# A change to a kernel

A Trainium2 kernel in raw Bass. Each change is traced through the code before it is run; then its result is given, and at the end why.

## The inputs

From the reference program:

~~~python
kernel_name = 'mk_flamingo_gated_d1_seqx_r8_82ab09'
~~~

The reference program's inputs, by name, type and shape:

~~~text
x: float32 [8, 128, 256]
ctx_2048: float32 [8, 128, 256]
g_xattn: float32 [1]
g_ffn: float32 [1]
L0_xattn_Wq: float32 [128, 128]
L0_xattn_bq: float32 [128]
L0_xattn_Wk: float32 [128, 128]
L0_xattn_bk: float32 [128]
L0_xattn_Wv: float32 [128, 128]
L0_xattn_bv: float32 [128]
L0_xattn_Wo: float32 [128, 128]
L0_xattn_bo: float32 [128]
L0_ffn_w_router: float32 [256, 32]
L0_ffn_corr_bias: float32 [32]
L0_ffn_gate_w: float32 [32, 256, 176]
L0_ffn_up_w: float32 [32, 256, 176]
L0_ffn_down_w: float32 [32, 176, 256]
L0_ffn_sh_gate_w: float32 [256, 352]
L0_ffn_sh_up_w: float32 [256, 352]
L0_ffn_sh_down_w: float32 [352, 256]
~~~

## The kernel

This version passes the check below. Parts that the changes do not touch are left out, as marked.

~~~python
from contextlib import ExitStack
import concourse.bass as bass
from concourse import mybir
F32 = mybir.dt.float32
F16 = mybir.dt.float16
I32 = mybir.dt.int32
U32 = mybir.dt.uint32
ALU = mybir.AluOpType
ACT = mybir.ActivationFunctionType
AXX = mybir.AxisListType.X
B, C, T = 8, 128, 256
NH, KC = 16, 8
NG, NJ = 4, 4
NE, M = 32, 176
MH = M // 2
KT = T // 128
GROUPS, TOPG, TOPK = 8, 4, 6
# ... lines 18 to 24 left out
CAP = N + 128
SPARE = NE * CAP
NB = (N * TOPK + NE * 127) // 128
PAY = T + 1 + NE
WB = 4
WR = 8
# ... lines 31 to 39 stand in the diff
TURNS = ["A0", "A1", "B0", "WO", "A2", "RK", "B1", "PROJ", "A3", "B2", "A4", "B3", "XT", "A5", "B4",
         "QS", "KS", "A6", "A7", "B5", "LG", "NMT", "B6", "B7"]
USES = [len(TURNS[s::RING]) for s in range(RING)]
# ... lines 43 to 46 left out
def build(nc, x, ctx_in, g_xattn, g_ffn, Wq, bq, Wk, bk, Wv, bv, Wo, bo, w_router, corr_bias,
          gate_w, up_w, down_w, sh_gate_w, sh_up_w, sh_down_w, out):
    with ExitStack() as stack:
        def sb(name, shape, dt=F32):
            return stack.enter_context(nc.sbuf_tensor(name, shape, dt))
        def sem(name):
            return stack.enter_context(nc.semaphore(name))
        ident = sb("ident", [128, 128])
        zeros = sb("zeros", [128, 128])
# ... lines 56 to 94 left out
        ring_w = wide[:, 0:WR * WX // 2].bitcast(F16)
# ... lines 96 to 125 left out
        number = counts[:, 2 * NE + 2:2 * NE + 3 + B]
        full = counts[:, 2 * NE + 3 + B:].rearrange("p (e k) -> p e k", k=8)
        dp = sb("dp", [128, 3, NE])
        place = sb("place", [128, 2, TOPK], U32)
        pad_place = sb("pad_place", [128, NE], U32)
# ... lines 131 to 138 stand in the diff
        draw = sb("draw", [MH, 2, 2, T])
        pk = sb("pk", [128, 2, WX], F16)
        W = pk[:, :, 0:WW].rearrange("p b (k a m) -> p b k a m", k=KT, a=2)
        D = pk[0:MH, :, WW:WX].rearrange("p b (c a n) -> p b c a n", c=2, a=2)
# ... lines 143 to 150 left out
        bxT = sb("bxT", [128, 2, 2, KT, 128], F16)
        bsg = sb("bsg", [128, 2, M])
# ... lines 153 to 159 stand in the diff
        ps = stack.enter_context(nc.psum_tensor("ps", [128, 8, 512], F32))
        def ring(job):
            s = slot(job)
            return ps[:, 2 * s:2 * s + 2, :].rearrange("p a b -> p (a b)")
        def od(par):
            return ps[:, 6 + par, :]
# ... lines 166 to 201 left out
        w_scaled = sem("w_scaled")
        w_hi = sem("w_hi")
        w_lo = sem("w_lo")
# ... lines 205 to 219 left out
        tb_step = sem("tb_step")
        table_filled = sem("table_filled")
# ... lines 222 to 228 stand in the diff
        bxT_done = sem("bxT_done")
        bgu_done = sem("bgu_done")
        bsilu_done = sem("bsilu_done")
        bh_done = sem("bh_done")
        bhT_filled = sem("bhT_filled")
        bhT_done = sem("bhT_done")
        by_filled = sem("by_filled")
        by_done = sem("by_done")
        added = [sem("added0"), sem("added1")]
        sums_in = sem("sums_in")
        tail_sum = sem("tail_sum")
# ... lines 240 to 246 stand in the diff
        block = stack.enter_context(nc.Block())
        def wait_filled(eng, job, n):
# ... lines 249 to 253 left out
            def step(instruction):
                done[0] += 1
                assert done[0] <= count
                instruction.then_inc(semaphore, 1)
                eng.wait_ge(semaphore, base + done[0])
# ... lines 259 to 279 left out
        def since(b, k):
            return not isinstance(b, int) or b >= k
# ... lines 282 to 292 left out
        def _(sp):
            for i, w in enumerate((Wq, Wk, Wv, Wo)):
                sp.dma_start(wnat[:, i, :], w).then_inc(consts_in, 16)
            for i, v in enumerate((bq, bk, bv, bo)):
                sp.dma_start(bias[:, i:i + 1], v.rearrange("(p a) -> p a", a=1)).then_inc(consts_in, 16)
            sp.dma_start(ctxb[:, :, :], ctx_in.rearrange("b p t -> p b t")).then_inc(ctx_in_s, 16)
            for i, v in enumerate((g_xattn, g_ffn)):
                sp.dma_start(gates[:, i:i + 1], v.partition_broadcast(128)).then_inc(consts_in, 16)
            sp.dma_start(wr[:, :, :], w_router.rearrange("(k p) e -> p k e", p=128)).then_inc(consts_in, 16)
            sp.dma_start(corr[:, :], corr_bias.partition_broadcast(128)).then_inc(consts_in, 16)
            def load_expert(par, gate, up, down):
                sp.dma_start(wraw[:, par, :, 0, :], gate.rearrange("(k p) m -> p k m", p=128)).then_inc(w_in[par], 16)
                sp.dma_start(wraw[:, par, :, 1, :], up.rearrange("(k p) m -> p k m", p=128)).then_inc(w_in[par], 16)
                sp.dma_start(draw[:, par, :, :], down.rearrange("(c p) n -> p c n", p=MH)).then_inc(w_in[par], 16)
            for e in range(2):
                load_expert(e, gate_w[e], up_w[e], down_w[e])
            sp.wait_ge(acc_done, B)
            for total in SUM:
                sp.dma_start(total[0:N].rearrange("(b p) t -> p b t", p=128), acc[:, :, :]).then_inc(zeroed, 16)
            sp.dma_start(SUM[1][N:N + 128], acc[:, 0, :]).then_inc(zeroed, 16)
            def period(kind, n):
                if kind >= B:
                    return
                for i in range(4):
                    r = n * 4 + i
                    sp.wait_ge(w_lo, r * 2 + 2)
                    if kind < B - 1 or i < 2:
                        load_expert(i % 2, gate_w[r + 2], up_w[r + 2], down_w[r + 2])
                    else:
                        cols = slice((i - 2) * M, (i - 1) * M)
                        load_expert(i % 2, sh_gate_w[:, cols], sh_up_w[:, cols], sh_down_w[cols, :])
                    if kind > 0 or i > 0:
                        sp.wait_ge(stored, r * 16)
                    sp.dma_start(PACK[r], pk[:, i % 2, :]).then_inc(stored, 16)
            periods(sp, period)
# ... lines 328 to 343 stand in the diff
                sp.wait_ge(added[i], 16 * ((NB + 1 - i) // 2))
                sp.dma_start((acc, acc1)[i][:, :, :], SUM[i][0:N].rearrange("(b p) t -> p b t", p=128)).then_inc(sums_in, 16)
            for b in range(B):
                sp.wait_ge(out_ready, b + 1)
                sp.dma_start(out[b], xs[:, b, :]).then_inc(out_done, 16)
            sp.wait_ge(out_done, 16 * B)
        @block.gpsimd
        def _(pool):
            pool.sem_inc(send_tick, 1)
            pool.wait_ge(memsets, 1)
            nc.gpsimd.affine_select(out=ident[:, :], in_=zeros[:, :], compare_op=ALU.not_equal, fill=1.0, base=0,
                                    pattern=[[-1, 128]], channel_multiplier=1).then_inc(pool_setup, 1)
            nc.gpsimd.affine_select(out=ob[:, 0:NG], in_=zeros[:, 0:NG], compare_op=ALU.not_equal, fill=1.0,
                                    base=-ROW, pattern=[[-32, NG]], channel_multiplier=1).then_inc(pool_setup, 1)
            nc.gpsimd.affine_select(out=tri[:, :], in_=zeros[:, :], compare_op=ALU.is_ge, fill=1.0, base=0,
# ... lines 359 to 367 left out
            def split_low(p):
                pool.wait_ge(split_hi, p + 1)
                nc.gpsimd.tensor_tensor(qkl[:, :, :], qk32[:, :, :], qkh[:, :, :], ALU.subtract).then_inc(split_lo, 1)
            def mask_v(par):
                for s in range(KT):
                    for J in range(NJ):
                        cols = slice(KC * J, KC * J + KC)
                        nc.gpsimd.tensor_tensor(
                            vM[:, par, s, J, :].rearrange("p (g c) -> p g c", c=32)[:, :, cols],
                            v32[:, s, :].rearrange("p (g c) -> p g c", c=32)[:, :, cols],
                            zeros[:, :].rearrange("p (g c) -> p g c", c=32)[:, :, cols], ALU.add).then_inc(v_masked, 1)
            def place_ctx(b):
                nc.gpsimd.tensor_tensor(ctxv[:, 0:128], ctxb[:, b, 0:128], zeros[:, :], ALU.add).then_inc(ctx_placed, 1)
                nc.gpsimd.tensor_tensor(ctxv[:, 128:T], ctxb[:, b, 128:T], zeros[:, :], ALU.add).then_inc(ctx_placed, 1)
# ... lines 382 to 384 left out
            nc.gpsimd.dma_start(XS[SPARE:SPARE + 128], filling[:, :]).then_inc(sent[0], 16)
            nc.gpsimd.dma_start(SUM[0][N:N + 128, 0:T], filling[:, 0:T]).then_inc(sent[1], 16)
# ... lines 387 to 404 stand in the diff
                par = kind % 2
                packs = kind < B
                if has(kind, "PROJ"):
                    if kind == 0:
                        pool.wait_ge(proj0_filled, 1)
                    else:
# ... lines 411 to 421 stand in the diff
                    nc.gpsimd.tensor_tensor(xT[:, c, :, 1, :], xT32[:, :, :], xT[:, c, :, 0, :], ALU.subtract)\
                        .then_inc(xT_lo, 1)
                if has(kind, "PROJ"):
                    wait_emptied(pool, "PROJ", n)
# ... lines 426 to 443 stand in the diff
            periods(pool, period)
            send(B - 1, (B - 1) % 2)
            pool.wait_ge(tb_step, 1)
            for e in range(NE):
                nc.gpsimd.indirect_dma_start(XS, bass.IndirectOffsetOnAxis(ap=pad_place[:, e:e + 1], axis=0),
                                             filling[:, :], None).then_inc(pads_sent, 16)
            def add_block(b, j):
# ... lines 451 to 453 left out
                pool.wait_ge(by_done, b + 1)
                pool.wait_ge(bid_done, b + 1)
                if since(b, 2):
                    pool.wait_ge(added[buf], (b - buf) * 8)
                pool.wait_ge(add_tick, b)
                nc.gpsimd.tensor_tensor(tick[:, 1:2], zeros[:, 0:1], zeros[:, 0:1], ALU.add).then_inc(add_tick, 1)
                nc.gpsimd.indirect_dma_start(SUM[buf], bass.IndirectOffsetOnAxis(ap=bid[:, j:j + 1], axis=0),
                                             by[:, j, :], None, compute_op=ALU.add).then_inc(added[buf], 16)
# ... lines 462 to 465 left out
        def _(act):
# ... lines 467 to 499 left out
            evacuate_qkv(ring("A1"), qkv0_ready, True)
# ... lines 501 to 507 left out
            def scale_weights(r, par):
                act.wait_ge(w_in[par], (r - par) * 24 + 48)
                act.activation(wraw[:, par, :, :, :], wraw[:, par, :, :, :], ACT.Copy, scale=WS).then_inc(w_scaled, 1)
                act.activation(draw[:, par, :, :], draw[:, par, :, :], ACT.Copy, scale=WS).then_inc(w_scaled, 1)
            def period(kind, n):
# ... lines 513 to 519 stand in the diff
                        continue
                    if job[0] == "B":
                        exps(int(job[1]), n - 1, n, kind)
                    elif job == "WO":
# ... lines 524 to 527 left out
                    elif job == "PROJ":
# ... lines 529 to 532 left out
                    elif job == "XT":
# ... lines 534 to 541 left out
                    elif job == "QS":
# ... lines 543 to 546 left out
                    elif job == "KS":
# ... lines 548 to 552 left out
                        if kind >= 1:
                            wait_filled(act, "A7", n - 1)
                        mask_k(1 - par)
                    elif job == "LG":
# ... lines 557 to 565 stand in the diff
                if not fresh:
                    act.wait_ge(y_done, i - 1)
                act.activation(hT[:, buf, 0, :, :], ps[0:MH, 2 + buf, 0:256].rearrange("p (c t) -> p c t", c=2),
# ... lines 569 to 575 left out
                if i >= 1:
                    high(i - 1, 1 - buf, i < 3)
            high(2 * B - 1, 1)
# ... lines 579 to 591 stand in the diff
                act.activation(bxT[:, buf, :, :, :],
                               ps[:, 6 + buf, :].bitcast(F16)[:, 0:512].rearrange("p (a k t) -> p a k t", a=2, k=KT),
                               ACT.Copy).then_inc(bxT_done, 1)
            def step(b, j):
                buf = j % 2
                fetch(b + WB - 1, (j + WB - 1) % WB)
                keep_xT(b + 1, 1 - buf)
                if until(b):
                    act.wait_ge(bgu_done, b + 1)
                    if since(b, 2):
                        act.wait_ge(bh_done, b - 1)
                    act.activation(bsg[:, buf, :], ps[:, buf, 0:M], ACT.Silu, scale=1.0 / WS).then_inc(bsilu_done, 1)
                if since(b, 1) and until(b - 1):
                    act.wait_ge(bhT_filled, b)
                    if since(b, 3):
                        act.wait_ge(by_filled, b - 1)
                    act.activation(bhT[:, 1 - buf, 0, :, :], ps[0:MH, 3 - buf, 0:256].rearrange("p (c t) -> p c t", c=2),
                                   ACT.Copy).then_inc(bhT_hi, 1)
# ... lines 610 to 612 left out
            act.wait_ge(table_ready, 1)
# ... lines 614 to 618 left out
        def _(pe):
# ... lines 620 to 625 left out
            for i in range(4):
                last = pe.transpose(ring("A0")[:, 128 * i:128 * i + 128], wnat[:, i, :], ident[:, :])
            last.then_inc(wt_filled, 1)
            def project(dst, par, b, semaphore):
                pe.matmul(dst[:, 0:T], wT[:, 0, :], xnb[:, par, :], start=True, stop=True)
                pe.matmul(dst[:, T:2 * T], wT[:, 1, :], ctxb[:, b, :], start=True, stop=True)
                for s in range(KT):
                    last = pe.matmul(dst[:, 512 + 128 * s:640 + 128 * s], ctxv[:, 128 * s:128 * s + 128], wT[:, 2, :],
                                     start=True, stop=True)
                last.then_inc(semaphore, 1)
            def stack_rows(dst, side, semaphore):
                for J in range(NJ):
                    cols = slice(T * J, T * J + T)
                    pe.matmul(dst[:, cols], pick[:, 2 * side, J, :, :, :].rearrange("p g r c -> p (g r c)"),
                              qkh[:, side, :], start=True, stop=False)
                    last = pe.matmul(dst[:, cols], pick[:, 2 * side + 1, J, :, :, :].rearrange("p g r c -> p (g r c)"),
                                     qkl[:, side, :], start=False, stop=True)
                last.then_inc(semaphore, 1)
# ... lines 644 to 647 left out
            project(ring("A1"), 0, 0, proj0_filled)
# ... lines 649 to 653 left out
            def scores_max(u, n, par):
# ... lines 655 to 657 left out
                for half in range(2):
                    last = pe.matmul(ring(f"A{u}")[:, 512 * half:512 * half + 512],
# ... lines 660 to 662 left out
                last.then_inc(filled[slot(f"A{u}")], 1)
            def scores_exp(u, n, par):
# ... lines 665 to 668 left out
                for half in range(2):
                    last = pe.matmul(ring(f"B{u}")[:, 512 * half:512 * half + 512],
# ... lines 671 to 673 left out
                last.then_inc(filled[slot(f"B{u}")], 1)
            def weigh(u, n, kind, par):
# ... lines 676 to 682 left out
                for g in range(NG):
# ... lines 684 to 686 left out
                    last = pe.matmul(od(par)[rows, T:2 * T], onesM[:, J, rows], Pb[:, u % NP, g, :],
                                     start=False, stop=(u == 7), skip_group_check=True, tile_position=(0, 32 * g))
                last.then_inc(p_used, 1)
# ... lines 690 to 694 left out
            def period(kind, n):
                par = kind % 2
                for job in TURNS:
# ... lines 698 to 717 left out
                    elif job == "XT":
                        pe.wait_ge(rs_step, 5 * (n - 1))
                        for k in range(KT):
                            last = pe.transpose(ring(job)[:, 128 * k:128 * k + 128],
                                                xn2[:, 128 * k:128 * k + 128], ident[:, :])
                        last.then_inc(filled[s], 1)
# ... lines 724 to 728 left out
                    elif job == "LG":
                        pe.wait_ge(xT_ready, n - 1)
                        for k in range(KT):
                            last = pe.matmul(ring(job)[:, 0:NE], xT32[:, k, :], wr[:, k, :], start=(k == 0),
                                             stop=(k == KT - 1))
                        last.then_inc(filled[s], 1)
                    elif job == "NMT":
                        wait_emptied(pe, "A7", n)
                        for tc in range(KT):
                            for J in range(NJ):
                                last = pe.transpose(ring(job)[:, T * J + 128 * tc:T * J + 128 * tc + 128],
                                                    nmx[:, tc, J, :, :].rearrange("p g c -> p (g c)"), ident[:, :])
                        last.then_inc(filled[s], 1)
                if has(kind, "B7"):
                    weigh(7, n, kind, 1 - par)
            periods(pe, period)
            def gate_up(i, k, par, fresh):
# ... lines 746 to 749 left out
                for kt in range(KT):
                    for a, w in ((0, 0), (0, 1), (1, 0)):
                        last = pe.matmul(ps[:, buf, 0:2 * M], xT[:, k, kt, a, :], W[:, par, kt, w, :],
                                         start=(n == 0), stop=(n == 5))
                        n += 1
                last.then_inc(gu_done, 1)
            def turn(i, buf, fresh):
# ... lines 757 to 759 left out
                for c in range(2):
                    last = pe.transpose(ps[0:MH, 2 + buf, 128 * c:128 * c + 128], h[:, buf, MH * c:MH * c + MH],
                                        ident[:, :])
                last.then_inc(hT_filled, 1)
            def down(i, buf, par, fresh):
# ... lines 765 to 768 left out
                for c in range(2):
                    for a, w in ((0, 0), (0, 1), (1, 0)):
                        last = pe.matmul(ps[:, 4 + buf, 0:T], hT[:, buf, a, c, :], D[:, par, c, w, :],
                                         start=(n == 0), stop=(n == 5))
                        n += 1
                last.then_inc(y_done, 1)
            pe.wait_ge(xT_lo, B)
            for job in ("WO", "XT", "LG"):
                wait_emptied(pe, job, B + 1)
            for i in range(2 * B + 2):
                if i < 2 * B:
                    pe.wait_ge(w_lo, 2 * (NE + i // B + 1))
# ... lines 781 to 785 left out
                if i == RANK_AT:
                    pe.wait_ge(o_step, 3 * B)
                    rank(B - 1, od(0), rank7_filled)
                if i == COUNT_AT:
                    pe.wait_ge(dp_step, DISPATCH_STEPS * B + 1)
                    pe.matmul(od(1)[:, 0:NE], ones16[:, :], emsum[:, :], start=True, stop=True)\
# ... lines 792 to 799 stand in the diff
                if not until(b):
# ... lines 801 to 808 stand in the diff
                                        ident16[:, :])
                last.then_inc(bxT_filled, 1)
# ... lines 811 to 825 stand in the diff
                            last = pe.matmul(ps[:, buf, 0:2 * M], bxT[:, buf, a, k, :],
                                             ring_w[:, bass.ds(place_0 + (2 * k + w) * 2 * M, 2 * M)],
                                             start=(n == 0), stop=(n == 5))
                            n += 1
# ... lines 830 to 845 stand in the diff
                            last = pe.matmul(ps[:, 4 + buf, 0:T], bhT[:, buf, a, c, :],
                                             ring_w[0:MH, bass.ds(place_2 + (WW + (2 * c + w) * T), T)],
                                             start=(n == 0), stop=(n == 5))
                            n += 1
                    last.then_inc(by_filled, 1)
            pe.wait_ge(acc_done, 3 * B)
            pe.wait_ge(table_ready, 1)
# ... lines 853 to 856 left out
        def _(dve):
            dve.memset(zeros[:, :], 0.0).then_inc(memsets, 1)
# ... lines 859 to 864 left out
            dve.memset(pk[64:128, :, WW:WX], 0.0).then_inc(memsets, 1)
            dve.memset(delta[:, :, :], 0.0).then_inc(memsets, 1)
            dve.memset(table[:, 0:2, PLACE_AT], 0).then_inc(memsets, 1)
            dve.wait_ge(memsets, 13)
            dve.memset(delta[:, 0, 0:NE - 1], float(WX)).then_inc(memsets, 1)
# ... lines 870 to 883 stand in the diff
            dve.tensor_copy(tri16[:, :], tri[:, :])
            dve.tensor_copy(ident16[:, :], ident[:, :])
            dve.tensor_copy(counts[:, :], counting[:, :]).then_inc(setup_done, 1)
            dve.wait_ge(setup_done, 1)
            dve.tensor_copy(filling[:, T:T + 1], number[:, B:B + 1])
# ... lines 889 to 901 left out
            dve.tensor_scalar(ve[:, :], mv[:, :, 1], EPS, None, ALU.add).then_inc(ln1, 1)
            dve.wait_ge(ln1_act, 2)
            step = link(dve, ln1, 2 * B + 1, 4)
            step(dve.tensor_tensor(r1[:, :], r0[:, :], r0[:, :], ALU.mult))
            step(dve.tensor_tensor(r2[:, :], r1[:, :], ve[:, :], ALU.mult))
            step(dve.tensor_scalar(r3[:, :], r2[:, :], -0.5, 1.5, ALU.mult, ALU.add))
            step(dve.tensor_tensor(rstd[:, :, 0], r3[:, :], r0[:, :], ALU.mult))
            def norm_x(b, par):
                dve.tensor_scalar(xnb[:, par, :], xs[:, b, :], mv[:, b, 0:1], rstd[:, b, 0:1], ALU.subtract, ALU.mult)\
# ... lines 911 to 923 left out
            def stack_maxima(n, par, kind):
# ... lines 925 to 927 left out
                dve.tensor_tensor(q2S[:, :, :], ring("NMT").rearrange("p (j t) -> p j t", j=NJ), qS[:, par, :, :],
                                  ALU.add).then_inc(emptied[slot("NMT")], 1)
# ... lines 930 to 933 left out
            def keep_keys(n, par, kind):
                if kind > 0:
                    wait_filled(dve, "B7", n)
# ... lines 937 to 943 left out
            def residual(n):
                c = n - 2
                wait_filled(dve, "WO", n)
                step = link(dve, x1_step, 5 * c, 5)
                dve.tensor_scalar(wo_t[:, :], ring("WO")[:, 0:T], bias[:, 3:4], tg[:, 0:1], ALU.add, ALU.mult)\
                   .then_inc(emptied[slot("WO")], 1)
                wait_emptied(dve, "WO", n)
# ... lines 951 to 957 left out
            def norm_x1(n, kind):
                c = n - 2
                dve.wait_ge(rs_act, 2 * c + 2)
                if kind > 2:
                    wait_filled(dve, "XT", n - 1)
# ... lines 963 to 968 left out
            def fill_row(n, par):
# ... lines 970 to 973 left out
                step(dve.tensor_copy(pay[:, par, T:T + 1], number[:, bass.ds(c, 1)]))
                step(dve.tensor_copy(pay16[par][:, 0:T], xn2[:, :]))
                step(dve.tensor_tensor(pay16[par][:, T:2 * T], xn2[:, :], pay16[par][:, 0:T], ALU.subtract))
            def route(n, par):
# ... lines 978 to 981 left out
                def row(i, w=NE):
                    return rt[:, i, 0:w]
                step(dve.tensor_scalar(row(0), el[:, :], 1.0, None, ALU.add))
                step(dve.reciprocal(row(1), row(0)))
                step(dve.tensor_tensor(row(2), row(1), corr[:, :], ALU.add))
                q = row(2).rearrange("p (g q) -> p g q", q=NQ)
                pair = q.rearrange("p g (a b) -> p g a b", b=2)
                hi, lo = row(3, 16), row(4, 16)
# ... lines 990 to 992 left out
                step(dve.tensor_tensor(row(5, 8), hv[:, :, 0], hv[:, :, 1], ALU.max))
                step(dve.tensor_tensor(row(6, 8), hv[:, :, 0], hv[:, :, 1], ALU.min))
                step(dve.tensor_tensor(row(7, 8), lv[:, :, 0], lv[:, :, 1], ALU.max))
                step(dve.tensor_tensor(row(8, 8), row(6, 8), row(7, 8), ALU.max))
                step(dve.tensor_tensor(row(9, 8), row(5, 8), row(8, 8), ALU.add))
                def best(values, width, count, r):
                    dve.tensor_copy(row(r + 1, 8), values[:, 0:8])
                    step(dve.max(row(r, 8), values))
                    kth = row(r, 8)[:, count - 1:count]
                    step(dve.tensor_scalar(row(r + 1, width), values, kth, None, ALU.is_gt))
                    step(dve.tensor_reduce(row(r + 2, 1), row(r + 1, width), AXX, ALU.add))
                    step(dve.tensor_scalar(row(r + 3, width), values, kth, None, ALU.is_equal))
                    step(dve.tensor_tensor_scan(row(r + 4, width), ones[:, 0:width], row(r + 3, width), row(r + 2, 1),
                                                ALU.mult, ALU.add))
                    step(dve.scalar_tensor_tensor(out=row(r + 5, width), in0=row(r + 4, width), scalar=float(count),
                                                  in1=row(r + 3, width), op0=ALU.is_le, op1=ALU.mult))
                    step(dve.tensor_tensor(row(r, width), row(r + 5, width), row(r + 1, width), ALU.add))
                    return row(r, width)
                gm = best(row(9, 8), 8, TOPG, 10)
                gmb = gm.unsqueeze(2).to_broadcast([128, GROUPS, NQ])
                step(dve.tensor_tensor(row(16).rearrange("p (g q) -> p g q", q=NQ), q, gmb, ALU.mult))
                step(dve.tensor_scalar(row(9, 8), gm, -1.0, 3.0e38, ALU.add, ALU.mult))
                step(dve.tensor_tensor(row(17).rearrange("p (g q) -> p g q", q=NQ),
                                       row(16).rearrange("p (g q) -> p g q", q=NQ),
                                       row(9, 8).unsqueeze(2).to_broadcast([128, GROUPS, NQ]), ALU.add))
                em = best(row(17), NE, TOPK, 18)
                step(dve.scalar_tensor_tensor(out=pay[:, par, T + 1:PAY], in0=em, scalar=1.0 / WS, in1=row(1),
                                              op0=ALU.mult, op1=ALU.mult))
                step(dve.tensor_copy(em16[:, :], em))
            def dispatch(c, par):
                step = link(dve, dp_step, DISPATCH_STEPS * c + 1, DISPATCH_STEPS)
                step(dve.tensor_tensor(dp[:, 1, :], dp[:, 0, :], em16[:, :], ALU.mult))
                dve.tensor_copy(dp[:, 2, 8:16], dp[:, 1, 0:8])
# ... lines 1026 to 1031 stand in the diff
                    if kind > 0:
                        wait_filled(dve, "PROJ", n - 1)
                    norm_x(n + 1, 1 - par)
                for u in range(8):
                    if has(kind, f"A{u}"):
                        maxima(u, n, kind)
                    if u == 1 and has(kind, "WO"):
                        residual(n)
                    if u == 2 and has(kind, "RK"):
                        wait_filled(dve, "RK", n)
                        dve.tensor_tensor(dp[:, 0, :], ring("RK")[:, 0:NE], first_row, ALU.add)\
# ... lines 1043 to 1052 stand in the diff
                        split(n + 1)
# ... lines 1054 to 1061 stand in the diff
                    norm_o(n, 1 - par)
            periods(dve, period)
            def low(i, buf):
                dve.wait_ge(hT_hi, i + 1)
                dve.tensor_tensor(hT[:, buf, 1, :, :], ps[0:MH, 2 + buf, 0:256].rearrange("p (c t) -> p c t", c=2),
                                  hT[:, buf, 0, :, :], ALU.subtract).then_inc(hT_lo, 1)
            def add(i):
# ... lines 1069 to 1071 left out
                dve.scalar_tensor_tensor(out=acc[:, k, :], in0=ps[:, 4 + i % 2, 0:T], scalar=1.0 / WS, in1=acc[:, k, :],
                                         op0=ALU.mult, op1=ALU.add).then_inc(acc_done, 1)
            def make_table():
                dve.wait_ge(counts_filled, 1)
                n_e = od(1)[:, 0:NE]
                step = link(dve, tb_step, 0, TABLE_STEPS)
                step(dve.tensor_tensor(pad_place[:, 0:NE], n_e, pad_row[:, 0:NE], ALU.add))
                step(dve.tensor_tensor(over[:, :, :], n_e.unsqueeze(2).to_broadcast([128, NE, 8]), full, ALU.is_gt))
                step(dve.tensor_reduce(tb[:, 0, :], over[:, :, :], AXX, ALU.add))
                step(dve.tensor_tensor_scan(tb[:, 1, :], ones[:, 0:NE], tb[:, 0, :], zeros[:, 0:1], ALU.mult, ALU.add))
                b = number[:, 0:1]
                step(dve.scalar_tensor_tensor(out=tb[:, 2, :], in0=tb[:, 1, :], scalar=b, in1=ones[:, 0:NE],
                                              op0=ALU.is_le, op1=ALU.mult, accum_out=cols[:, 0:1]))
                step(dve.scalar_tensor_tensor(out=tb[:, 3, :], in0=tb[:, 1, :], scalar=b, in1=tb[:, 0, :],
                                              op0=ALU.is_le, op1=ALU.mult, accum_out=cols[:, 1:2]))
                step(dve.tensor_tensor(cols[:, 2:3], b, cols[:, 1:2], ALU.subtract))
                step(dve.tensor_scalar(cols[:, 3:4], cols[:, 2:3], 128.0, None, ALU.mult))
# ... lines 1089 to 1098 stand in the diff
                if i < 2 * B:
                    dve.wait_ge(silu_done, i + 1)
                    if i >= 2:
                        dve.wait_ge(hT_filled, i - 1)
                    dve.scalar_tensor_tensor(out=h[:, i % 2, :], in0=ps[:, i % 2, M:2 * M], scalar=1.0 / WS,
                                             in1=sg[:, i % 2, :], op0=ALU.mult, op1=ALU.mult).then_inc(h_done, 1)
                if 1 <= i <= 2 * B:
                    low(i - 1, (i - 1) % 2)
                if i >= 3:
                    add(i - 3)
                if i == RANK_AT:
                    dve.wait_ge(rank7_filled, 1)
                    dve.tensor_tensor(dp[:, 0, :], od(0)[:, 0:NE], first_row, ALU.add).then_inc(rank7_read, 1)
                    dve.wait_ge(rank7_read, 1)
                    dispatch(B - 1, (B - 1) % 2)
                if i == COUNT_AT:
# ... lines 1115 to 1124 stand in the diff
                                         op0=ALU.mult, op1=ALU.add).then_inc(fin_done, 1)
            def step(b, j):
                buf = j % 2
                if until(b):
                    dve.wait_ge(bx_in[j], (b - j) * 4 + 16)
# ... lines 1130 to 1137 stand in the diff
                        dve.wait_ge(bhT_filled, b - 1)
                    dve.scalar_tensor_tensor(out=bh[:, buf, :], in0=ps[:, buf, M:2 * M],
                                             scalar=bx[:, j, bass.ds(e + (T + 1), 1)], in1=bsg[:, buf, :],
                                             op0=ALU.mult, op1=ALU.mult).then_inc(bh_done, 1)
                if since(b, 1) and until(b - 1):
                    dve.wait_ge(bhT_filled, b)
                    dve.wait_ge(bhT_hi, b)
                    dve.tensor_tensor(bhT[:, 1 - buf, 1, :, :], ps[0:MH, 3 - buf, 0:256].rearrange("p (c t) -> p c t", c=2),
                                      bhT[:, 1 - buf, 0, :, :], ALU.subtract).then_inc(bhT_done, 1)
                if since(b, 2) and until(b - 2):
                    dve.wait_ge(by_filled, b)
                    if since(b, 6):
                        dve.wait_ge(added[buf], (b - buf) * 8 - 32)
                    dve.tensor_scalar(by[:, (j - 2) % WB, :], ps[:, 4 + buf, 0:T], 1.0 / WS, None, ALU.mult)\
                       .then_inc(by_done, 1)
# ... lines 1153 to 1155 left out
            for b in range(B):
                dve.tensor_tensor(acc1[:, b, :], acc[:, b, :], acc1[:, b, :], ALU.add).then_inc(tail_sum, 1)
            for b in range(B):
                dve.wait_ge(tail_sum, b + 1)
                dve.scalar_tensor_tensor(out=xs[:, b, :], in0=acc1[:, b, :], scalar=tg[:, 1:2], in1=xs[:, b, :],
                                         op0=ALU.mult, op1=ALU.add).then_inc(out_ready, 1)
# ... lines 1162 to 1166 left out
def kernel(**inputs):
    import numpy as np
    import concourse.bacc as bacc
    from concourse.bass_utils import run_bass_kernel_spmd
# ... lines 1171 to 1179 left out
~~~

## The check

Each version is built for the chip and then run in the instruction-level simulator with its race detector on. The run must end, and the outputs must be finite and agree with the reference within bounds. A version can fail by a data race, a semaphore race, a deadlock, NaN or inf, wrong values, a read of memory that it has not written, or a refusal by the build. The simulator fills memory that was never written with NaN and refuses most reads of bytes that still belong to an earlier tile.

## Change 1, to the kernel above

~~~diff
--- before.py
+++ after.py
@@ -31,9 +31,9 @@
 WW = KT * 2 * 2 * M
 WD = 2 * 2 * T
 WX = WW + WD
-ROW_AT, PLACE_AT, EXPERT_AT, COLS = 0, 1, 5, 8
-TABLE_STEPS = 15
-PACK_AT = ["WO", "XT", "B5", "B7"]
+LOADS_AT, ROW_AT, PLACE_AT, EXPERT_AT, COLS = 0, 1, 2, 4, 5
+TABLE_STEPS = 12
+PACK_AT = ["A1", "A3", "A5", "A7"]
 RANK_AT, COUNT_AT, TABLE_AT = 0, 2, 5
 RING = 3
 NP = 4
@@ -131,8 +131,8 @@
         filling = sb("filling", [128, PAY])
         tb = sb("tb", [128, 4, NE])
         over = sb("over", [128, NE, 8])
-        cols = sb("cols", [128, 11])
-        delta = sb("delta", [128, 4, NE])
+        cols = sb("cols", [128, 9])
+        delta = sb("delta", [128, 2, NE])
         table = sb("table", [1, 128, COLS], I32)
         blocks_to = sb("blocks_to", [1, NE], I32)
         wraw = sb("wraw", [128, 2, KT, 2, M])
@@ -153,7 +153,7 @@
         bh = sb("bh", [128, 2, M])
         bhT = sb("bhT", [MH, 2, 2, 2, 128], F16)
         by = sb("by", [128, WB, T])
-        tick = sb("tick", [128, 3])
+        tick = sb("tick", [128, 2])
         XS = nc.dram_tensor("rows_by_expert", (SPARE + 128, PAY), F32).ap()
         PACK = nc.dram_tensor("split_weights", (NE, 128, WX), F16).ap()
         SUM = [nc.dram_tensor(f"routed_sum{i}", (N + 128, T), F32).ap() for i in range(2)]
@@ -222,7 +222,7 @@
         table_ready = sem("table_ready")
         bx_in = [sem(f"bx_in{j}") for j in range(WB)]
         stored = sem("stored")
-        even_odd_in = [sem("even_experts_in"), sem("odd_experts_in")]
+        experts_in = sem("experts_in")
         bhT_hi = sem("bhT_hi")
         bid_done = sem("bid_done")
         bxT_filled = sem("bxT_filled")
@@ -240,7 +240,6 @@
         pay_step = sem("pay_step")
         send_tick = sem("send_tick")
         add_tick = sem("add_tick")
-        w_tick = sem("w_tick")
         rank7_read = sem("rank7_read")
         out_ready = sem("out_ready")
         out_done = sem("out_done")
@@ -328,16 +327,16 @@
             sp.wait_ge(stored, 16 * NE)
             sp.wait_ge(p_used, 8 * B)
             def fetch_expert(e, u):
-                sp.dma_start(ring_w[:, WX * u:WX * u + WX], PACK[e]).then_inc(even_odd_in[u % 2], 16)
+                sp.dma_start(ring_w[:, WX * u:WX * u + WX], PACK[e]).then_inc(experts_in, 16)
             for e in range(WR):
-                if e >= 2:
-                    sp.wait_ge(even_odd_in[e % 2], 16 * (e // 2))
+                if e >= 1:
+                    sp.wait_ge(experts_in, 16 * e)
                 fetch_expert(e, e)
             sp.wait_ge(table_ready, 1)
             with sp.Fori(0, NE // WR - 1) as t:
                 for u in range(WR):
                     last_block = sp.value_load(blocks_to[0:1, bass.ds(t * WR + u, 1)], min_val=1, max_val=NB + 1)
-                    sp.wait_ge(even_odd_in[u % 2], t * (8 * WR) + (16 * (u // 2) + 8 * WR))
+                    sp.wait_ge(experts_in, t * (16 * WR) + 16 * (u + WR))
                     sp.wait_ge(by_filled, last_block)
                     fetch_expert(t * WR + (WR + u), u)
             for i in range(2):
@@ -387,18 +386,10 @@
             pool.wait_ge(qkv0_ready, 3)
             split_low(0)
             mask_v(0)
-            def split_weights(r, par, kind):
-                pool.wait_ge(w_scaled, r * 2 + 2)
-                if kind > 0:
-                    pool.wait_ge(stored, (r - 1) * 16)
-                if kind > 0 or par > 0:
-                    pool.wait_ge(w_tick, r)
-                nc.gpsimd.tensor_tensor(tick[:, 0:1], zeros[:, 0:1], zeros[:, 0:1], ALU.add).then_inc(w_tick, 1)
-                raw = wraw[:, par, :, :, :].rearrange("p k a m -> p k (a m)")
-                nc.gpsimd.tensor_copy(W[:, par, :, 0, :], raw).then_inc(w_hi, 1)
-                nc.gpsimd.tensor_copy(D[:, par, :, 0, :], draw[:, par, :, :]).then_inc(w_hi, 1)
+            def low_weights(r, par):
                 pool.wait_ge(w_hi, r * 2 + 2)
-                nc.gpsimd.tensor_tensor(W[:, par, :, 1, :], raw, W[:, par, :, 0, :], ALU.subtract).then_inc(w_lo, 1)
+                nc.gpsimd.tensor_tensor(W[:, par, :, 1, :], wraw[:, par, :, :, :].rearrange("p k a m -> p k (a m)"),
+                                        W[:, par, :, 0, :], ALU.subtract).then_inc(w_lo, 1)
                 nc.gpsimd.tensor_tensor(D[:, par, :, 1, :], draw[:, par, :, :], D[:, par, :, 0, :], ALU.subtract)\
                     .then_inc(w_lo, 1)
             def period(kind, n):
@@ -411,11 +402,11 @@
                         wait_filled(pool, "PROJ", n - 1)
                     place_ctx(n + 1)
                 if packs:
-                    split_weights(n * 4, 0, kind)
+                    low_weights(n * 4, 0)
                 if has(kind, "PROJ"):
                     split_low(n + 1)
                 if packs:
-                    split_weights(n * 4 + 1, 1, kind)
+                    low_weights(n * 4 + 1, 1)
                 if has(kind, "XT"):
                     c = n - 2
                     wait_emptied(pool, "XT", n)
@@ -426,18 +417,18 @@
                     pool.wait_ge(p_used, 8 * n)
                     mask_v(1 - par)
                 if packs:
-                    split_weights(n * 4 + 2, 0, 1)
+                    low_weights(n * 4 + 2, 0)
                 if has(kind, "RK"):
                     send(n - 3, 1 - par)
                 if packs:
-                    split_weights(n * 4 + 3, 1, 1)
+                    low_weights(n * 4 + 3, 1)
                 if kind == B:
-                    split_weights(NE, 0, 1)
-                    split_weights(NE + 1, 1, 1)
+                    low_weights(NE, 0)
+                    low_weights(NE + 1, 1)
             def send(c, par):
                 pool.wait_ge(dp_step, DISPATCH_STEPS * (c + 1) + 1)
                 pool.wait_ge(send_tick, c + 1)
-                nc.gpsimd.tensor_tensor(tick[:, 2:3], zeros[:, 0:1], zeros[:, 0:1], ALU.add).then_inc(send_tick, 1)
+                nc.gpsimd.tensor_tensor(tick[:, 0:1], zeros[:, 0:1], zeros[:, 0:1], ALU.add).then_inc(send_tick, 1)
                 for k in range(TOPK):
                     nc.gpsimd.indirect_dma_start(XS, bass.IndirectOffsetOnAxis(ap=place[:, par, k:k + 1], axis=0),
                                                  pay[:, par, :], None).then_inc(sent[par], 16)
@@ -513,7 +504,7 @@
                 par = kind % 2
                 c = n - 2
                 for job in TURNS:
-                    if job in PACK_AT and kind < B:
+                    if job in PACK_AT[:4 if kind < B else 2 if kind == B else 0]:
                         i = PACK_AT.index(job)
                         scale_weights(n * 4 + i, i % 2)
                     if not has(kind, job):
@@ -557,9 +548,6 @@
                         wait_filled(act, job, n)
                         act.wait_ge(rt_step, ROUTE_STEPS * c)
                         act.activation(el[:, :], ring(job)[:, 0:NE], ACT.Exp, scale=-1.0).then_inc(emptied[slot(job)], 1)
-                if kind == B:
-                    scale_weights(NE, 0)
-                    scale_weights(NE + 1, 1)
             periods(act, period)
             def high(i, buf, fresh=False):
                 act.wait_ge(hT_filled, i + 1)
@@ -579,13 +567,18 @@
             def fetch(b, j):
                 if not until(b):
                     return
-                r = act.value_load(table[0:1, bass.ds(b, 1), ROW_AT:ROW_AT + 1].rearrange("p a b -> p (a b)"), min_val=0, max_val=SPARE)
+                r = nc.values_load(table[0:1, bass.ds(b, 1), ROW_AT:ROW_AT + 1].rearrange("p a b -> p (a b)"),
+                                   engines=[mybir.EngineType.Activation], min_val=0, max_val=SPARE,
+                                   skip_runtime_bounds_check_because="the table's making takes the minimum with SPARE")
                 if since(b, WB):
                     act.wait_ge(bh_done, b - WB + 1)
                 act.dma_start(bx[:, j, :], XS[bass.ds(r, 128)]).then_inc(bx_in[j], 16)
             def keep_xT(b, buf):
                 if not until(b):
                     return
+                loads = act.value_load(table[0:1, bass.ds(b, 1), LOADS_AT:LOADS_AT + 1].rearrange("p a b -> p (a b)"),
+                                       min_val=16, max_val=16 * NE)
+                act.wait_ge(experts_in, loads)
                 act.wait_ge(bxT_filled, b + 1)
                 if since(b, 2):
                     act.wait_ge(bgu_done, b - 1)
@@ -792,8 +785,8 @@
                       .then_inc(counts_filled, 1)
                 if i == TABLE_AT:
                     pe.wait_ge(tb_step, TABLE_STEPS)
-                    for k in range(5):
-                        last = pe.matmul(od(k // 4)[0:1, 128 * (k % 4):128 * (k % 4) + 128], cols[:, 6 + k:7 + k],
+                    for k in range(3):
+                        last = pe.matmul(od(0)[0:1, 128 * k:128 * k + 128], cols[:, 6 + k:7 + k],
                                          ident[:, :], start=True, stop=True)
                     last.then_inc(table_filled, 1)
             def turn_x(b, j):
@@ -801,8 +794,6 @@
                     return
                 buf = j % 2
                 pe.wait_ge(bx_in[j], (b - j) * 4 + 16)
-                if since(b, 2):
-                    pe.wait_ge(bxT_done, b - 1)
                 for k in range(2 * KT):
                     part = slice(128 * k, 128 * k + 128)
                     last = pe.transpose(ps[:, 6 + buf, :].bitcast(F16)[:, part], bx[:, j, 0:T].bitcast(F16)[:, part],
@@ -811,15 +802,12 @@
             def step(b, j):
                 buf = j % 2
                 turn_x(b + 1, (j + 1) % WB)
-                place_2, place_0, evens, odds = nc.values_load_multi_w_load_instructions(
-                    table[0:1, bass.ds(b, 1), PLACE_AT:EXPERT_AT].rearrange("p a b -> p (a b)"),
-                    engines=[mybir.EngineType.PE], min_val=0, max_val=(WR - 1) * WX)[1]
+                place_2, place_0 = nc.values_load_multi_w_load_instructions(
+                    table[0:1, bass.ds(b, 1), PLACE_AT:PLACE_AT + 2].rearrange("p a b -> p (a b)"),
+                    engines=[mybir.EngineType.PE], min_val=0, max_val=(WR - 1) * WX,
+                    skip_runtime_bounds_check_because="a place is WX times the expert's number modulo WR")[1]
                 if until(b):
                     pe.wait_ge(bxT_done, b + 1)
-                    pe.wait_ge(even_odd_in[0], evens)
-                    pe.wait_ge(even_odd_in[1], odds)
-                    if since(b, 2):
-                        pe.wait_ge(bh_done, b - 1)
                     n = 0
                     for k in range(KT):
                         for a, w in ((0, 0), (0, 1), (1, 0)):
@@ -830,16 +818,12 @@
                     last.then_inc(bgu_done, 1)
                 if since(b, 1) and until(b - 1):
                     pe.wait_ge(bh_done, b)
-                    if since(b, 3):
-                        pe.wait_ge(bhT_done, b - 2)
                     for c in range(2):
                         last = pe.transpose(ps[0:MH, 3 - buf, 128 * c:128 * c + 128],
                                             bh[:, 1 - buf, MH * c:MH * c + MH], ident[:, :])
                     last.then_inc(bhT_filled, 1)
                 if since(b, 2) and until(b - 2):
                     pe.wait_ge(bhT_done, b - 1)
-                    if since(b, 4):
-                        pe.wait_ge(by_done, b - 3)
                     n = 0
                     for c in range(2):
                         for a, w in ((0, 0), (0, 1), (1, 0)):
@@ -870,14 +854,11 @@
             by_slot = delta[:, 0, :].rearrange("p (a b) -> p a b", b=WR)
             dve.wait_ge(memsets, 14)
             dve.memset(by_slot[:, 0:NE // WR - 1, WR - 1], -float(WX * (WR - 1))).then_inc(memsets, 1)
-            by_pair = delta[:, :, :].rearrange("p r (a b) -> p r a b", b=2)
-            dve.memset(by_pair[:, 1, 0:NE // 2 - 1, 1], 16.0).then_inc(memsets, 1)
-            dve.memset(by_pair[:, 2, :, 0], 16.0).then_inc(memsets, 1)
-            dve.memset(delta[:, 3, 0:NE - 1], 1.0).then_inc(memsets, 1)
+            dve.memset(delta[:, 1, 0:NE - 1], 1.0).then_inc(memsets, 1)
             dve.memset(emsum[:, :], 0.0).then_inc(dp_step, 1)
             for k in range(B):
                 dve.memset(acc[:, k, :], 0.0).then_inc(acc_done, 1)
-            dve.wait_ge(memsets, 18)
+            dve.wait_ge(memsets, 16)
             for J in range(NJ):
                 dve.memset(onesM[:, J, :].rearrange("p (g c) -> p g c", c=32)[:, :, KC * J:KC * J + KC], 1.0)
             dve.wait_ge(pool_setup, 7)
@@ -1026,6 +1007,15 @@
                 step(dve.max(dp[:, 2, 0:8], dp[:, 1, :]))
                 step(dve.tensor_scalar(place[:, par, :], dp[:, 2, 0:TOPK], -1.0, None, ALU.add))
                 step(dve.tensor_tensor(emsum[:, :], emsum[:, :], em16[:, :], ALU.add))
+            def high_weights(r, par, kind):
+                if kind > B:
+                    return
+                dve.wait_ge(w_scaled, r * 2 + 2)
+                if kind > 0:
+                    dve.wait_ge(stored, (r - 1) * 16)
+                dve.tensor_copy(W[:, par, :, 0, :], wraw[:, par, :, :, :].rearrange("p k a m -> p k (a m)"))\
+                   .then_inc(w_hi, 1)
+                dve.tensor_copy(D[:, par, :, 0, :], draw[:, par, :, :]).then_inc(w_hi, 1)
             def period(kind, n):
                 par = kind % 2
                 if has(kind, "PROJ"):
@@ -1043,10 +1033,14 @@
                            .then_inc(emptied[slot("RK")], 1)
                         wait_emptied(dve, "RK", n)
                         dispatch(n - 3, 1 - par)
+                    if u == 2:
+                        high_weights(n * 4, 0, kind)
                     if u == 3 and has(kind, "WO"):
                         norm_x1(n, kind)
                     if u == 5 and has(kind, "WO"):
                         fill_row(n, par)
+                    if u == 5 and kind < B:
+                        high_weights(n * 4 + 1, 1, kind)
                     if u == 4 and has(kind, "PROJ"):
                         wait_emptied(dve, "PROJ", n)
                         dve.wait_ge(k_masked, 4 * (n + 1))
@@ -1054,8 +1048,14 @@
                 if has(kind, "NMT"):
                     stack_maxima(n, par, kind)
                     keep_keys(n, par, kind)
+                if kind < B:
+                    high_weights(n * 4 + 2, 0, 1)
                 if has(kind, "LG"):
                     route(n, par)
+                if kind < B:
+                    high_weights(n * 4 + 3, 1, 1)
+                elif kind == B:
+                    high_weights(NE + 1, 1, 1)
                 if has(kind, "B7"):
                     if kind > 1:
                         wait_filled(dve, "WO", n)
@@ -1089,10 +1089,9 @@
                 step(dve.scalar_tensor_tensor(out=cols[:, 4:5], in0=cols[:, 0:1], scalar=float(CAP), in1=cols[:, 3:4],
                                               op0=ALU.mult, op1=ALU.add))
                 step(dve.tensor_scalar(cols[:, 6:7], cols[:, 4:5], float(SPARE), None, ALU.min))
-                for k in range(4):
+                for k in range(2):
                     step(dve.scalar_tensor_tensor(out=tb[:, 2, :], in0=tb[:, 1, :], scalar=b, in1=delta[:, k, :],
                                                   op0=ALU.is_le, op1=ALU.mult, accum_out=cols[:, 7 + k:8 + k]))
-                step(dve.tensor_scalar(cols[:, 8:9], cols[:, 8:9], 16.0, None, ALU.add))
                 dve.tensor_scalar(blocks_to[:, :], tb[0:1, 1, :], 1.0, None, ALU.add)
             dve.wait_ge(zeroed, 16 * 3)
             for i in range(2 * B + 3):
@@ -1115,10 +1114,12 @@
                     make_table()
                 if i == TABLE_AT:
                     dve.wait_ge(table_filled, 1)
-                    dve.tensor_copy(table[:, :, ROW_AT], od(0)[0:1, 0:128])
-                    dve.tensor_copy(table[:, 2:128, PLACE_AT], od(0)[0:1, 128:254])
-                    dve.tensor_copy(table[:, :, PLACE_AT + 1:EXPERT_AT], od(0)[0:1, 128:512].rearrange("p (k b) -> p b k", k=3))
-                    dve.tensor_copy(table[:, :, EXPERT_AT], od(1)[0:1, 0:128]).then_inc(table_ready, 1)
+                    row, weights, expert = (od(0)[0:1, 128 * k:128 * k + 128] for k in range(3))
+                    dve.tensor_scalar(table[:, :, LOADS_AT], expert, 1.0, 16.0, ALU.add, ALU.mult)
+                    dve.tensor_copy(table[:, :, ROW_AT], row)
+                    dve.tensor_copy(table[:, 2:128, PLACE_AT], weights[:, 0:126])
+                    dve.tensor_copy(table[:, :, PLACE_AT + 1], weights)
+                    dve.tensor_copy(table[:, :, EXPERT_AT], expert).then_inc(table_ready, 1)
             for b in range(B):
                 dve.wait_ge(acc_done, 2 * B + b + 1)
                 dve.scalar_tensor_tensor(out=xs[:, b, :], in0=acc[:, b, :], scalar=tg[:, 1:2], in1=xs[:, b, :],
@@ -1130,8 +1131,9 @@
                     if since(b, WB):
                         dve.wait_ge(added[buf], (b - buf) * 8 - 16)
                     dve.tensor_copy(bid[:, j:j + 1], bx[:, j, T:T + 1]).then_inc(bid_done, 1)
-                    e = dve.value_load(table[0:1, bass.ds(b, 1), EXPERT_AT:EXPERT_AT + 1].rearrange("p a b -> p (a b)"), min_val=0,
-                                       max_val=NE - 1)
+                    e = nc.values_load(table[0:1, bass.ds(b, 1), EXPERT_AT:EXPERT_AT + 1].rearrange("p a b -> p (a b)"),
+                                       engines=[mybir.EngineType.DVE], min_val=0, max_val=NE - 1,
+                                       skip_runtime_bounds_check_because="an expert's number, counted from 0 to 31")
                     dve.wait_ge(bsilu_done, b + 1)
                     dve.wait_ge(bid_done, b + 1)
                     if since(b, 2):
~~~

### Trace

1. The hunks in order:
- Constants: table columns LOADS 0, ROW 1, PLACE 2 and 3, EXPERT 4, COLS 5. TABLE_STEPS goes 15→12, and PACK_AT becomes A1, A3, A5, A7.
- `cols` 9 wide, `delta` 2 rows, `tick` 2 wide; all shrink.
- `experts_in` replaces two parity semaphores; `w_tick` is gone.
- SP: expert fetches become serial on one semaphore.
- Pool: the fp16 high halves leave; `low_weights` keeps the subtractions. `send` uses tick column 0.
- ACT: `scale_weights` at new turns, kind B included. `fetch` uses `nc.values_load`. `keep_xT` waits for `experts_in`.
- PE: three table columns in `od(0)`. Waits on bxT_done, the expert semaphores, bh_done, bhT_done and by_done are removed.
- DVE: memset count 18→16, new `high_weights`, two delta passes, new table copies, and `e` through `nc.values_load`.

2. Table arithmetic. `make_table` has 10 linked steps up to `cols[:, 6:7]` (pad_place, over, reduce, scan, cols 0, 1, 2, 3, 4, 6). The loop of two makes 12, equal to TABLE_STEPS. It writes `cols[:, 7:8]` and `cols[:, 8:9]`, inside width 9. PE turns columns 6, 7, 8 into `od(0)` 0:384, one bank, each with start and no later accumulation, so clearing bits harms nothing. DVE slices k=0,1,2 are row, weights, expert. LOADS is (expert+1)*16, from 16 to 512, which fits the bounds of its load.

3. Are all table bytes written? LOADS, ROW, column 3 and EXPERT are full. Column 2 gets entries 2:128, and the memset `table[:, 0:2, PLACE_AT]` covers 0:2. Only the last copy increments `table_ready`. VectorE is strict FIFO, so the earlier writes precede it. Closed.

4. Memsets. After `wait_ge(memsets, 13)`, delta row 0 makes 14, by_slot 15, delta row 1 makes 16; the wait is 16. Places run 0..7*WX, then the -7*WX at slot 7 returns them to 0 for expert 8. Past the last block the expert sum is 31. `cols 6` is clamped to SPARE, so the row load is bounded even without the runtime check.

5. `experts_in`. Fetch e waits 16*e. In the loop, t=0 u=0 waits 128, t=1 u=3 waits 128+176=304 (19 loads, next is expert 19), and t=2 u=7 waits 256+240=496 (31 loads, next is expert 31). Only one load is ever in flight, so 16*(e+1) means exactly that expert e landed. The Trainium skill (DMA: Bandwidth & Descriptors) warns against two DMAs in flight on one semaphore; that does not occur here.

6. PE no longer waits for experts. Does it read `ring_w` before the data? Gate-up b waits `bxT_done` b+1, and ACT's copy for b comes after `act.wait_ge(experts_in, loads)` for the same b. The down product of b comes two steps later. Overwriting still needs `by_filled, last_block`. Ordered transitively.

7. Can ACT's early wait deadlock? Down of block q happens at PE step q+2, after `bxT_done` q+3, hence after the expert of q+2 is loaded. Loading expert E needs the last block of E-8. A cycle needs fewer than about two blocks over seven experts. Assuming N = 1024 (B·128), 6144 choices over 32 experts give about 192 rows each, so about two blocks each. The old gate-up wait had the same need at the same block. No cycle with drawn data.

8. Removed PE waits, at step b:
- `turn_x(b+1)` needs bxT_done b; step b-1 waited for exactly b.
- Gate-up b needs bh_done b-1 for bank buf; step b-1's transposes waited b-1, and bh follows bsilu.
- Transposes of b-1 into bank 3-buf need bhT_done b-2; step b-1's down waited b-2, and that DVE op itself waits `bhT_hi`.
- Down b-2 into bank 4+buf needs by of block b-4. DVE issues that in step b-2, while bhT of block b-2 is in step b-1, later in the same FIFO. PE waits `bhT_done, b-1`, which is that later op. At b=4: by of block 0 is in DVE step 2, bhT_done reaches 3 in step 3. At the tail b=NB+1: bhT_done NB is in step NB, by of NB-3 in step NB-1. Closed by strict FIFO completion.

9. `high_weights` hazards. For r, pk[r%2] was last stored as r-2; `stored` (r-1)*16 covers r-2 and stores are serial. r=0 and r=1 need none; r=2 waits 16. r=32 waits 496, r=33 waits 512, and SP makes 32 stores. Pool writes the low half only after `w_hi` 2r+2, which follows DVE's stored wait and the w_scaled wait. SP reloads wraw after `w_lo` 2r+2, so both readers are finished. The D copy over partitions 64..87 follows the memset on the same engine, behind `wait_ge(memsets, 13)`. Shapes [128,KT,2M] match, and fp32 SBUF to fp16 SBUF is legal on VectorE.

10. Deadlock in a middle period n. ACT scales 4n at A1; its load follows w_lo of 4n-2, made in period n-1. DVE at u=2 needs A2 and RK, and ACT reaches B0 right after A1. `high_weights(4n)` then frees Pool's low and SP's load of 4n+2, which ACT awaits at A5. ACT at A3 needs 4n+1, whose load follows w_lo 4n-1 of the previous period. DVE's 4n+1 is at u=5, and PE's A5 needs only ACT's work before A5.

11. ACT at A7 awaits load 4n+3, i.e. w_lo of 4n+1. Pool first does `split_low(n+1)`, fed by DVE u=4. Nothing there needs ACT at A7. DVE's 4n+2 comes after `keep_keys`, needing A5's scaling and the store of 4n; 4n+3 comes after `route`, needing A7's scaling and the store of 4n+1. Pool's low 4n+3 follows `send(n-3)`, fed by u=2.

12. Ends. At kind B, PACK_AT[:2] makes ACT scale 32 at A1 and 33 at A3, placed before the `has` test. DVE does 32 at u=2 and 33 after the loop, and Pool's two lows are last; w_lo ends at 68, what PE waits for at i≥B. For kind>B, ACT has an empty list, DVE returns, and Pool has neither branch.

13. `tick`: send writes column 0, add column 1, width 2; `send_tick` still orders its writes. The removed `w_tick` had no other printed user. The keyword of `nc.values_load` is not shown elsewhere in the kernel; its acceptance by the builder cannot be checked here, though the PE call of the same family is already used inside a step.

14. No fault follows from any step. The riskiest access is PE's down write into bank 4+buf without `by_done`; `pe.wait_ge(bhT_done, b - 1)` together with DVE's strict order closes it. The next riskiest is the reordered DVE/ACT/Pool/SP weight chain, which steps 10 to 12 find acyclic. The forecast is a pass, with residual risk in the left-out lines and the builder's call forms.

Verdict before the run: it passes the check (chance of passing: 84 in 100).

### Result

The version passed the check.

## Why change 1 passed

A near version deadlocked:

~~~text
DeadlockException: Deadlock detected!
simulate(): machine quiescent with 10 timeline(s) still parked — deadlock:
  Core 0: PE waits for DVE, DVE waits for ACT, ACT waits for PE.
  The program has branches, so an instruction said to be still to come may never run.
  Core 0: PE is stuck at I-3623 (Matmult, kernel.py:717): rs_step (Sem134) is 30 and must be >= 35. DVE I-6513 (TensorTensor, kernel.py:948) would add 1, but comes 4 instructions after I-6508, where DVE is stuck; 9 more instructions would add to it.
[cut]
~~~

From that version to this one:

~~~diff
--- before.py
+++ after.py
@@ -505,5 +505,5 @@
                 c = n - 2
                 for job in TURNS:
-                    if job in PACK_AT and kind < B:
+                    if job in PACK_AT[:4 if kind < B else 2 if kind == B else 0]:
                         i = PACK_AT.index(job)
                         scale_weights(n * 4 + i, i % 2)
@@ -549,7 +549,4 @@
                         act.wait_ge(rt_step, ROUTE_STEPS * c)
                         act.activation(el[:, :], ring(job)[:, 0:NE], ACT.Exp, scale=-1.0).then_inc(emptied[slot(job)], 1)
-                if kind == B:
-                    scale_weights(NE, 0)
-                    scale_weights(NE + 1, 1)
             periods(act, period)
             def high(i, buf, fresh=False):
~~~

The easiest place to break was the hand-over of the two last weight sets in the period where `kind == B`. DVE now runs `high_weights(n * 4, 0, kind)` at `u == 2`. With n = 8, that is r = 32, so `dve.wait_ge(w_scaled, r * 2 + 2)` wants 66, while 32 earlier sets give 64. ACT must supply the rest before it needs anything that DVE makes after `u == 2`. The line `if job in PACK_AT[:4 if kind < B else 2 if kind == B else 0]:` does so: set 32 is scaled at turn A1, before XT. Its raw load needs only `w_lo` of set 30, finished in the period before.

The near version scaled both sets after the whole `TURNS` loop. Its message shows PE at the XT transpose: `pe.wait_ge(rs_step, 5 * (n - 1))` wants 35 and finds 30. `norm_x1`, at `u == 3`, stands behind DVE's wait. The message closes the ring with DVE waiting for ACT and ACT for PE. DVE's wait is likely the one for 66, and ACT's the XT fill, whose lines are left out. The deciding rule comes from the code and the message: an in-order engine stuck at a wait cannot reach the increment that the others need.

The trace in hindsight. The forecast was right. Step 12 decided it, by putting ACT's set 32 at A1 and DVE's at `u == 2`; step 10's load rule covers n = 8 as well. Neither spells out the ring through XT and `rs_step` that later scaling would close, and step 14 ranks the `by_done` removal above it.

12 table steps, 16 memsets, `experts_in` waits 128, 304 and 496, and `w_lo` 68 all hold.

Step 7 assumed N = 1024. Step 13 left the builder's acceptance of `nc.values_load` open; the pass settles that, and that step 7's expert wait does not hang on the tested inputs. A run of this version on the chip: not run.

To carry over. When work moves to another in-order engine, check the final, shortened period separately: each producer must issue its part before it waits on anything that the consumer issues after its own wait.
